# A change to a kernel

A Trainium2 kernel in Tile for eight cores. Each change is traced through the code before it is run; then its result is given, and at the end why.

## The inputs

From the reference program:

~~~python
kernel_name = 'mk_adaln_d1_jaxref_r8_ee359a'
~~~

The reference program's inputs, by name, type and shape, before any split over the cores:

~~~text
L0_attn_x: bfloat16 [4, 256, 512]
L0_attn_Wq: bfloat16 [512, 512]
L0_attn_Wk: bfloat16 [512, 128]
L0_attn_Wv: bfloat16 [512, 128]
L0_attn_Wo: bfloat16 [512, 512]
L0_ffn_w12: bfloat16 [1024, 512]
L0_ffn_b12: bfloat16 [1024]
L0_ffn_w3: bfloat16 [512, 512]
L0_ffn_b3: bfloat16 [512]
L0_c: bfloat16 [4, 512]
L0_wmod: bfloat16 [512, 3072]
~~~

## The kernel

This version passes the check below.

~~~python
import numpy as np
import ml_dtypes
import concourse.bass as bass
from concourse import mybir
from concourse.libnrt import (
    TRN2_NUM_CORES_PER_NODE,
    PhysicalAddress,
    get_dma_mask_from_physical,
    logical_to_physical_core_id,
)
A = mybir.ActivationFunctionType
O = mybir.AluOpType
BF = mybir.dt.bfloat16
F32 = mybir.dt.float32
CORES = ("core_a", "core_b", "hbm")
GROUPS = [list(range(8))]
def input_shard_spec():
    return {
        "L0_attn_x": (("core_a", "core_b"), None, None),
        "L0_ffn_w12": (CORES, None),
        "L0_ffn_w3": (CORES, None),
        "L0_wmod": (None, CORES),
    }
def _consts():
    inv = 1.0 / 10000.0 ** (np.arange(0, 16, 2) / 16.0)
    rot = np.zeros((128, 128), np.float32)
    for j in range(4):
        b = 32 * j
        for r in range(8):
            for a, c in ((r, r), (r + 24, r), (r + 8, r + 8), (r + 16, r + 8),
                         (r + 8, r + 16), (r + 16, r + 16), (r, r + 24), (r + 24, r + 24)):
                rot[b + a, b + c] = 1.0
    perm = np.zeros((2, 128, 256), np.float32)
    rest = np.zeros((2, 128, 256 + 128 + 128), np.float32)
    for h in range(2):
        order = [np.arange(64) + 64 * blk for blk in (h, 1 - h, 3 - h, 2 + h)]
        t0 = np.concatenate(order[:2])
        t1 = np.concatenate(order[2:])
        tok = np.concatenate([t0, t1])
        ang = tok[None, :] * inv[:, None]
        cos, sin = np.cos(ang), np.sin(ang)
        rest[h, :, 0:256] = np.tile(np.concatenate([cos, cos, sin, -sin], 0), (4, 1))
        for k, t in enumerate((t0, t1)):
            perm[h, t - 128 * k, 128 * k + np.arange(128)] = 1.0
            rest[h, :, 256 + 64 * k:320 + 64 * k] = t[:, None] <= t[None, :64]
        rest[h, :, 384:512] = rot
    return perm.astype(ml_dtypes.bfloat16), rest.astype(ml_dtypes.bfloat16)
def kernel(tc, ins, outs):
    E = mybir.EngineType
    with (
        tc.sbuf_pool(name="sb", bufs=1) as sb,
        tc.psum_pool(name="ps", bufs=1) as ps,
        tc.manual_schedule(engines={E.PE, E.Activation, E.DVE, E.Pool, E.SP}),
    ):
        _body(tc, ins, outs, sb, ps)
def _body(tc, ins, outs, sb, ps):
    nc = tc.nc
    E = mybir.EngineType
    pe, dve, act, pool, sp = nc.tensor, nc.vector, nc.scalar, nc.gpsimd, nc.sync
    ins = {k: v[tuple(slice(None) for _ in v.shape)] for k, v in ins.items()}
    x, out = ins["L0_attn_x"], outs[0][:, :, :]
    cperm, crest = _consts()
    cperm = nc.inline_tensor(cperm, name="adaln_perm")
    crest = nc.inline_tensor(crest, name="adaln_rest")
    def T(name, shape, dt=BF, **kw):
        return sb.tile(shape, dt, name=name, **kw)
    def S(name, dt=F32):
        return ps.tile([128, 2, 512 if dt is F32 else 1024], dt, tag="S", bufs=2, name=name)
    def OB(name, shape, dt=F32):
        return ps.tile(list(shape), dt, tag="o", bufs=2, name=name)
    def TB(name, shape, dt=F32):
        return ps.tile(list(shape), dt, tag="t", bufs=2, name=name)
    ones = T("ones", [128, 512])
    onef = T("onef", [128, 1], F32)
    eps = T("eps", [128, 1], F32)
    vz = T("vz", [128, 2, 8, 48])
    oz = T("oz", [128, 48])
    every = [T(f"every{b}", [128, 7, 512]) for b in range(1)]
    ident = T("ident", [128, 128])
    sel = T("sel", [8, 8, 128])
    c16 = T("c16", [16, 128])
    wm = T("wm", [128, 4, 384])
    xt = [T(f"x{k}", [128, 512]) for k in range(2)]
    pmt = T("pmt", [128, 256])
    cst = T("cst", [128, 512])
    wk = T("wk", [128, 4, 128])
    wv = T("wv", [128, 4, 128])
    wq = [T(f"wq{s}", [128, 4, 256]) for s in range(2)]
    wo = T("wo", [128, 4, 512])
    w12s = T("w12s", [128, 512])
    w3s = T("w3s", [64, 512])
    b12 = T("b12", [1, 1024])
    b3 = T("b3", [1, 512])
    kp = "(c p) f -> p c f"
    wmd = ins["L0_wmod"].rearrange(kp, p=128)
    wqd = ins["L0_attn_Wq"].rearrange(kp, p=128)
    sp.dma_start(out=c16[:], in_=ins["L0_c"].rearrange("b (c p) -> (b c) p", p=128))
    sp.dma_start(out=xt[0][:], in_=x[0, 0:128, :])
    sp.dma_start(out=xt[1][:], in_=x[0, 128:256, :])
    sp.dma_start(out=wm[:, 0:2], in_=wmd[:, 0:2])
    sp.dma_start(out=wm[:, 2:4], in_=wmd[:, 2:4])
    sp.dma_start(out=wk[:], in_=ins["L0_attn_Wk"].rearrange(kp, p=128))
    sp.dma_start(out=wq[0][:], in_=wqd[:, :, 0:256])
    act.preload_act_table_set("exp_and_others")
    pid = act.partition_id()
    h01 = pid % 2
    act.dma_start(out=pmt[:], in_=cperm[bass.ds(h01, 1), :, :].rearrange("o p f -> (o p) f"))
    rope = cst[:, 0:256]
    mask = [cst[:, 256:320], cst[:, 320:384]]
    rotP = cst[:, 384:512]
    perm = [pmt[:, 0:128], pmt[:, 128:256]]
    dve.memset(ones[:], 1.0)
    pool.affine_select(out=ident[:], in_=ones[:, 0:128], pattern=[[-1, 128]], compare_op=O.is_equal,
                       fill=0.0, base=0, channel_multiplier=1)
    pool.memset(eps[:], 1e-5)
    pool.memset(onef[:], 1.0)
    pool.memset(vz[:], 0.0)
    pool.memset(oz[:], 0.0)
    pool.memset(oz[:, 16:32], 1.0)
    pool.tensor_copy(sel[:], ident[0:8, 0:8].unsqueeze(2).to_broadcast([8, 8, 128]))
    early = S("early")
    def warm(n, cols=512):
        for _ in range(n):
            pe.matmul(early[:, 0, 0:cols], ones[:, 0:128], ones[:, 0:cols], start=True, stop=True)
    warm(4)
    th = T("th", [16, 128], F32)
    sc16 = T("sc16", [16, 128])
    sct = T("sct", [128, 4, 4])
    act.activation(th[:], c16[:], A.Tanh, scale=0.5)
    act.preload_act_table_set("natural_log_exp_and_others")
    dve.scalar_tensor_tensor(sc16[:], th[:], 1.0, c16[:], op0=O.add, op1=O.mult)
    pct = TB("pct", (128, 16), BF)
    pe.transpose(pct[:], sc16[:], ident[0:16, 0:16])
    mv = [T(f"mv{k}", [128, 2], F32) for k in range(3)]
    rs = [T(f"rs{k}", [128, 1], F32) for k in range(3)]
    hn = [T(f"hn{k}", [128, 512]) for k in range(2)]
    def stats(k, srcs):
        st = T(f"st{k}", [128, len(srcs), 6], F32)
        for i, src in enumerate(srcs):
            dve.bn_stats(st[:, i, :], src)
        dve.bn_aggr(mv[k][:], st[:].rearrange("p n s -> p (n s)"))
    def rstd(k):
        act.activation(rs[k][:], mv[k][:, 1:2], A.Ln, bias=eps[:, 0:1])
        act.activation(rs[k][:], rs[k][:], A.Exp, scale=-0.5)
    def norm_x(k):
        dve.tensor_scalar(hn[k][:], xt[k][:], mv[k][:, 0:1], rs[k][:, 0:1], op0=O.subtract, op1=O.mult)
    stats(0, [xt[0][:]])
    dve.tensor_copy(sct[:], pct[:].rearrange("p (b c) -> p c b", b=4))
    rstd(0)
    stats(1, [xt[1][:]])
    norm_x(0)
    warm(3)
    pm = TB("pm", (128, 3, 4))
    def pm_mm(k):
        for j in range(3):
            pe.matmul(pm[:, j, :], wm[:, k, 128 * j:128 * (j + 1)], sct[:, k, :], start=k == 0 and j == 0, stop=k == 3,
                      skip_group_check=True)
    pm_mm(0)
    pm_mm(1)
    warm(1)
    pm_mm(2)
    pm_mm(3)
    act.activation(rs[1][:], mv[1][:, 1:2], A.Ln, bias=eps[:, 0:1])
    msend = T("msend", [128, 8, 3], F32)
    for h in range(2):
        act.activation(msend[:].rearrange("p (b h) j -> p b h j", h=2)[:, :, h, :],
                       pm[:].rearrange("p j b -> p b j"), A.Copy, scale=0.5)
    act.activation(rs[1][:], rs[1][:], A.Exp, scale=-0.5)
    norm_x(1)
    act.copy(wq[1][0:1, 0, 0:1], msend[0:1, 0, 0:1])
    act.dma_start(out=cst[:], in_=crest[bass.ds(h01, 1), :, :].rearrange("o p f -> (o p) f"))
    sp.dma_start(out=wq[1][:], in_=wqd[:, :, 256:512])
    sp.dma_start(out=wv[:], in_=ins["L0_attn_Wv"].rearrange(kp, p=128))
    sp.dma_start(out=w12s[:], in_=ins["L0_ffn_w12"])
    sp.dma_start(out=w3s[:], in_=ins["L0_ffn_w3"])
    wod = ins["L0_attn_Wo"].rearrange("(s a i d) f -> s i a d f", s=2, a=8, i=2, d=16)
    for s in range(2):
        for i in range(2):
            sp.dma_start(out=wo[:, 2 * s + i, :], in_=wod[s, i])
    sp.dma_start(out=b12[:], in_=ins["L0_ffn_b12"].unsqueeze(0))
    sp.dma_start(out=b3[:], in_=ins["L0_ffn_b3"].unsqueeze(0))
    modr = T("modr", [128, 8, 3], F32)
    with tc.collective(replica_groups=GROUPS, shared_outs=[modr[:]], sems=1) as cc:
        (recv,) = cc.sems
        inc = cc.remote_dma_broadcast_einops(modr[:], msend[:], remote_sem=recv, rearrange="R p S f -> S p R f")
        cc.wait_inc(recv, inc, acquire=[modr[:]])
    mod = modr[:].rearrange("p r j -> p (r j)")
    sa, ca, ga, sb_, cb, gb = (mod[:, 4 * i:4 * i + 4] for i in range(6))
    wk2 = T("wk2", [128, 4, 8, 2, 16])
    wq2 = T("wq2", [128, 4, 2, 4, 4, 2, 16])
    wk5 = wk[:].rearrange("p c (g d) -> p c g d", g=8)
    wq6 = [w[:].rearrange("p c (j i d) -> p c i j d", j=4, i=4) for w in wq]
    wkd = wk2[:].rearrange("p c (s j) a d -> p c s (j a d)", s=2)
    wqd_ = wq2[:].rearrange("p c s i j a d -> p c s i (j a d)")
    def dupq(eng, c, s):
        eng.tensor_copy(wq2[:, c, s], wq6[s][:, c].unsqueeze(3).to_broadcast([128, 4, 4, 2, 16]))
    phT = [OB("phT", (128, 2, 256), BF) for _ in range(2)]
    phf = [phT[f // 2][:, f % 2, :] for f in range(4)]
    for k in range(2):
        for f in range(4):
            pe.transpose(phf[f][:, 128 * k:128 * (k + 1)], hn[k][:, 128 * f:128 * (f + 1)], perm[k])
        warm(1, 256)
    warm(1, 256)
    ca1 = T("ca1", [128, 4], F32)
    hT = T("hT", [128, 4, 256])
    dve.tensor_scalar(ca1[:], ca, 1.0, None, op0=O.add)
    cb1 = T("cb1", [128, 4], F32)
    sg = T("sg", [128, 2, 4], F32)
    ab = T("ab", [128, 2, 4], F32)
    gc = T("gc", [128, 8])
    gT = T("gT", [8, 128])
    gbc = []
    gab = mod.rearrange("p (k f) -> p k f", f=4)[:, 2:6:3, :]
    def mod_h(eng, f):
        if eng is act:
            act.activation(hT[:, f, :], phf[f], A.Identity, scale=ca1[:, f:f + 1], bias=sa[:, f:f + 1])
        else:
            dve.tensor_scalar(hT[:, f, :], phf[f], ca1[:, f:f + 1], sa[:, f:f + 1], op0=O.mult, op1=O.add)
    def gate_rows(n):
        pg = TB("pg", (128, 512))
        for f in range(4):
            pe.matmul(pg[:, 128 * f:128 * (f + 1)], sel[:, 4 * n + f, :], gT[:], start=True, stop=True)
        g = T(f"gbc{n}", [128, 512])
        act.copy(g[:], pg[:])
        gbc.append(g)
    mod_h(dve, 0)
    mod_h(act, 2)
    mod_h(dve, 1)
    mod_h(act, 3)
    dve.tensor_copy(wk2[:], wk5.unsqueeze(3).to_broadcast([128, 4, 8, 2, 16]))
    dve.tensor_scalar(sg[:], gab, 0.0, 0.5, op0=O.is_ge, op1=O.subtract)
    dve.tensor_tensor(ab[:], gab, sg[:], op=O.mult)
    dve.scalar_tensor_tensor(gc[:].rearrange("p (k f) -> p k f", k=2), ab[:], 0.125, sg[:], op0=O.max, op1=O.mult)
    pgt = TB("pgt", (8, 128), BF)
    pe.transpose(pgt[:], gc[:], ident[:])
    dve.tensor_scalar(gT[:], pgt[:], 4.0, None, op0=O.mult)
    gate_rows(0)
    gate_rows(1)
    dupq(pool, 1, 0)
    dupq(pool, 3, 0)
    pool.tensor_scalar(cb1[:], cb, 1.0, None, op0=O.add)
    dupq(dve, 0, 0)
    dupq(dve, 2, 0)
    kcs = T("kcs", [128, 2, 256])
    krT = T("krT", [128, 2, 256])
    qT = [T(f"qT{s}", [128, 4, 128]) for s in range(2)]
    qown = hT[:].rearrange("p c (k t) -> p c k t", k=2)[:, :, :, 0:64]
    rq = rope.rearrange("p (k t) -> p k t", k=2)[:, :, 0:64].unsqueeze(1).to_broadcast([128, 2, 2, 64])
    pk = [None, None]
    pq = [[None, None], [None, None]]
    forder = (0, 2, 1, 3)
    zorder = (0, 1, 2, 3)
    def k_mm(s):
        pk[s] = OB("pk", (128, 256))
        for n, c in enumerate(forder):
            pe.matmul(pk[s][:], wkd[:, c, s], hT[:, c, :], start=n == 0, stop=n == 3)
    def k_rope(s):
        dve.tensor_tensor(kcs[:, s, :], pk[s][:], rope, op=O.mult)
    def k_rot(s):
        pr = OB("pr", (128, 256))
        pe.matmul(pr[:], rotP, kcs[:, s, :], start=True, stop=True)
        if s:
            dve.tensor_copy(krT[:, s, :], pr[:])
        else:
            act.copy(krT[:, s, :], pr[:])
    def q_mm(s, b, ap):
        for i in range(2):
            for n, c in enumerate(forder):
                pe.matmul(ap[:, 128 * i:128 * i + 128].rearrange("p (k t) -> p k t", k=2), wqd_[:, c, s, 2 * b + i],
                          qown[:, c], start=n == 0, stop=n == 3)
        pq[s][b] = ap
    def q_rope(s, b):
        dve.tensor_tensor(qT[s][:, 2 * b:2 * b + 2, :].rearrange("p i (k t) -> p i k t", k=2),
                          pq[s][b].rearrange("p (i k t) -> p i k t", i=2, k=2), rq, op=O.mult)
    k_mm(0)
    k_rope(0)
    pqa = S("pqa")
    q_mm(0, 0, pqa[:, 0, 0:256])
    q_rope(0, 0)
    q_mm(0, 1, early[:, 1, 0:256])
    q_rope(0, 1)
    k_rot(0)
    k_mm(1)
    k_rope(1)
    et = {}
    oT = T("oT", [128, 2, 256])
    oL = [None, None]
    lnl = T("lnl", [128, 2, 256], F32)
    def scores0(u):
        s, j0 = divmod(2 * u, 4)
        t0 = S("t0")
        for d in range(2):
            j = j0 + d
            r = slice(32 * j, 32 * j + 32)
            pe.matmul(t0[:, d, :], krT[r, s, 0:128], qT[s][r], start=True, stop=True, tile_position=(32 * j, 0))
        e0 = T("e0", [128, 8, 128], bufs=4)
        act.activation(e0[:].rearrange("p (d i) t -> p d (i t)", d=2), t0[:], A.Exp, scale=0.25)
        et[u] = [e0]
    def scores1(u):
        s, j0 = divmod(2 * u, 4)
        t1 = [TB("t1", (128, 256)) for _ in range(2)]
        for d in range(2):
            j = j0 + d
            r = slice(32 * j, 32 * j + 32)
            pe.matmul(t1[d][:], krT[r, s, 128:256], qT[s][r, :, 64:128], start=True, stop=True,
                      tile_position=(32 * j, 0))
        e1 = T("e1", [128, 8, 64], bufs=4)
        for d in range(2):
            act.activation(e1[:, 4 * d:4 * d + 4, :].rearrange("p i t -> p (i t)"), t1[d][:], A.Exp, scale=0.25)
        et[u].append(e1)
    def mask0(u):
        e0 = et[u][0]
        dve.tensor_tensor(e0[:, :, 0:64], e0[:, :, 0:64], mask[0].unsqueeze(1).to_broadcast([128, 8, 64]), op=O.mult)
    def mask1(u):
        e1 = et[u][1]
        dve.tensor_tensor(e1[:], e1[:], mask[1].unsqueeze(1).to_broadcast([128, 8, 64]), op=O.mult)
    def pvs(u):
        e0, e1 = et[u]
        s, j0 = divmod(2 * u, 4)
        if oL[s] is None:
            oL[s] = OB("oL", (128, 2, 256))
        for kt in range(2):
            for hh in range(2):
                z = slice(16 - 16 * hh, 48 - 16 * hh)
                for w in range(2):
                    for d in range(2):
                        j = j0 + d
                        o = oL[s][32 * j:32 * j + 32, w, :].rearrange("p (i q) -> p i q", i=2)
                        i0 = 4 * d + 2 * hh
                        rhs = e1[:, i0:i0 + 2, :] if kt else e0[:, i0:i0 + 2, :]
                        lhsT = oz[:, z] if w else vz[:, kt, 4 * s + j, z]
                        pe.matmul(o[:, :, 64:128] if kt else o, lhsT, rhs, start=kt == 0 and hh == 0 and w == 0,
                                  stop=kt == 1 and hh == 1, tile_position=(0, 32 * j), skip_group_check=True)
    def norm(s):
        rl = T("rl", [128, 256], F32, bufs=2)
        act.activation(lnl[:, s, :], oL[s][:, 1, :], A.Ln)
        for i in range(2):
            c = slice(128 * i, 128 * i + 128)
            act.activation(rl[:, c], lnl[:, s, c], A.Exp, scale=-1.0)
            dve.tensor_tensor(oT[:, s, c], oL[s][:, 0, c], rl[:, c], op=O.mult)
    wog = T("wog", [128, 4, 512])
    w3g = T("w3g", [128, 4, 512])
    b3g = T("b3g", [1, 512])
    for c in range(2):
        dupq(pool, c, 1)
    scores0(0)
    dupq(dve, 2, 1)
    dupq(dve, 3, 1)
    scores1(0)
    scores0(1)
    k_rot(1)
    pv = OB("pv", (128, 2, 128))
    for k in range(2):
        for c in range(4):
            pe.matmul(pv[:, k, :], hT[:, c, 128 * k:128 * (k + 1)], wv[:, c, :], start=c == 0, stop=c == 3)
    dve.tensor_copy(vz[:, :, :, 16:32], pv[:].rearrange("p k (g d) -> p k g d", g=8))
    pq1 = [OB("pq1", (128, 256)) for _ in range(2)]
    q_mm(1, 0, pq1[0][:])
    q_mm(1, 1, pq1[1][:])
    mask0(0)
    q_rope(1, 0)
    q_rope(1, 1)
    scores1(1)
    pw = OB("pw", (128, 768), BF)
    for c in range(4):
        pe.transpose(pw[:, 128 * c:128 * (c + 1)], w12s[:, 128 * c:128 * (c + 1)], ident[:])
    for c in range(4):
        pe.transpose(pw[:, 512 + 64 * c:512 + 64 * (c + 1)], w3s[:, 128 * c:128 * (c + 1)], ident[0:64, 0:64])
    for c in range(2):
        pool.tensor_tensor(wog[:, c, :], wo[:, c, :], gbc[0][:], op=O.mult)
    dve.tensor_tensor(b3g[:], b3[:], gbc[1][0:1, :], op=O.mult)
    wsend = T("wsend", [128, 768])
    mask1(0)
    scores0(2)
    dve.tensor_copy(wsend[:], pw[:])
    scores1(2)
    mask0(1)
    pvs(0)
    mask1(1)
    scores0(3)
    wall = T("wall", [128, 8, 768])
    with tc.collective(replica_groups=GROUPS, shared_outs=[wall[:]], sems=1) as cc:
        (recv,) = cc.sems
        inc = cc.remote_dma_broadcast_einops(wall[:], wsend[:], remote_sem=recv, repeat="R p f -> S p R f")
        cc.wait_inc(recv, inc, acquire=[wall[:]])
    w12T = wall[:, :, 0:512].rearrange("p r (c m) -> p r c m", c=4)
    w3T = wall[:, :, 512:768].rearrange("p r (c n) -> p r c n", c=4)
    for c in range(2, 4):
        pool.tensor_tensor(wog[:, c, :], wo[:, c, :], gbc[0][:], op=O.mult)
    pool.memset(every[0][:], 0.0)
    def w3_gate(eng, c):
        eng.tensor_tensor(w3g[:, c, :].rearrange("p (r n) -> p r n", r=8), w3T[:, :, c, :],
                          gbc[1][:].rearrange("p (r n) -> p r n", r=8), op=O.mult)
    w3_gate(pool, 0)
    w3_gate(pool, 1)
    pvs(1)
    mask0(2)
    scores1(3)
    mask1(2)
    px = [TB("px", (128, 256)) for _ in range(2)]
    def x_mm(px):
        for b in range(2):
            pe.matmul(px[b][0:64, :], perm[0][:, 0:64], xt[0][:, 256 * b:256 * (b + 1)], start=True, stop=False,
                      skip_group_check=True)
            pe.matmul(px[b][64:128, :], perm[1][:, 0:64], xt[1][:, 256 * b:256 * (b + 1)], start=True, stop=False,
                      skip_group_check=True)
    def wo_mm(px, c, stop=False):
        for b in range(2):
            pe.matmul(px[b][:], oT[:, c // 2, 128 * (c % 2):128 * (c % 2) + 128], wog[:, c, 256 * b:256 * (b + 1)],
                      start=False, stop=stop, skip_group_check=True)
    pvs(2)
    mask0(3)
    mask1(3)
    norm(0)
    x_mm(px)
    pvs(3)
    wo_mm(px, 0)
    wo_mm(px, 1)
    norm(1)
    wo_mm(px, 2)
    wo_mm(px, 3, True)
    w3_gate(dve, 2)
    okc = T("okc", [128, 1], F32)
    bad = T("bad", [1, 1], mybir.dt.int32)
    def check():
        sq = T("sq", [128, 512], F32)
        flat = lnl[:].rearrange("p s q -> p (s q)")
        dve.tensor_tensor(sq[:], flat, flat, op=O.mult)
        dve.tensor_scalar(sq[:], sq[:], 3600.0, 0.0, op0=O.is_le, op1=O.add, accum_out=okc[:])
    def check_sum():
        pc = OB("pc", (1, 1))
        pe.matmul(pc[:], okc[:], onef[:], start=True, stop=True)
        dve.tensor_scalar(bad[:], pc[:], 65536.0, None, op0=O.not_equal)
    def safe_attention():
        pmx = TB("pmx", (128, 128), BF)
        nm = T("nm", [128, 256], F32)
        pe.transpose(pmx[:], cst[:, 256:384], ident[:])
        dve.memset(nm[0:64, 128:256], -1e30)
        dve.memset(nm[64:128, 0:128], 0.0)
        dve.tensor_scalar(nm[0:64, 0:128], pmx[0:64, :], 1.0, 1e30, op0=O.subtract, op1=O.mult)
        dve.tensor_scalar(nm[64:128, 128:256], pmx[64:128, :], 1.0, 1e30, op0=O.subtract, op1=O.mult)
        on = T("on", [128, 2, 2, 4, 2, 16])
        for h in range(32):
            s, j, hh, ii = h // 16, h // 4 % 4, h // 2 % 2, h % 2
            r = slice(32 * j, 32 * j + 32)
            p = S("psafe")
            pe.matmul(p[:, 0, 0:256], qT[s][r, h % 4, :], krT[r, s, :], start=True, stop=True,
                      tile_position=(32 * j, 0))
            sm = T("sm", [128, 256], F32, bufs=2)
            mx = T("mx", [128, 1], F32, bufs=2)
            ls = T("ls", [128, 1], F32, bufs=2)
            es = T("es", [128, 256], bufs=2)
            eT = T("eT", [128, 2, 128], bufs=2)
            dve.tensor_tensor(sm[:], p[:, 0, 0:256], nm[:], op=O.add)
            dve.reduce_max(mx[:], sm[:], axis=mybir.AxisListType.X)
            dve.tensor_scalar(mx[:], mx[:], -0.25, None, op0=O.mult)
            act.activation(es[:], sm[:], A.Exp, scale=0.25, bias=mx[:, 0:1], accum_out=ls[:])
            pT = TB("pT", (128, 2, 128), BF)
            for kt in range(2):
                pe.transpose(pT[:, kt, :], es[:, 128 * kt:128 * kt + 128], ident[:])
            dve.tensor_copy(eT[:], pT[:])
            po = OB("po", (128, 16))
            for kt in range(2):
                pe.matmul(po[:], eT[:, kt, :], vz[:, kt, 4 * s + j, 16:32], start=kt == 0, stop=kt == 1)
            dve.reciprocal(ls[:], ls[:])
            dve.tensor_scalar(on[:, s, ii, j, hh, :], po[:], ls[:, 0:1], None, op0=O.mult)
        for s in range(2):
            for ii in range(2):
                pT = TB("pT", (128, 2, 128), BF)
                pe.transpose(pT[:, 0, :], on[:, s, ii].rearrange("p j h d -> p (j h d)"), ident[:])
                dve.tensor_copy(oT[:, s, 128 * ii:128 * ii + 128], pT[:, 0, :])
    res = T("res", [128, 512])
    def rest(px, guarded):
        pz = [S("pz") for _ in range(2)]
        def warm2(n, cols=512):
            for _ in range(n):
                pe.matmul(pz[0][:, 0, 0:cols], ones[:, 0:128], ones[:, 0:cols], start=True, stop=True)
        warm2(5)
        h2 = T("h2", [128, 512])
        stats(2, [px[b][:] for b in range(2)])
        nm2 = T("nm2", [128, 1], F32)
        act.activation(rs[2][:], mv[2][:, 1:2], A.Ln, bias=eps[:, 0:1])
        act.activation(rs[2][:], rs[2][:], A.Exp, scale=-0.5)
        h2T = T("h2T", [128, 4, 128])
        if guarded:
            w3_gate(dve, 3)
        dve.scalar_tensor_tensor(nm2[:], mv[2][:, 0:1], -1.0, rs[2][:], op0=O.mult, op1=O.mult)
        dve.tensor_scalar(h2[:, 0:256], px[0][:], mv[2][:, 0:1], rs[2][:, 0:1], op0=O.subtract, op1=O.mult)
        act.activation(h2[:, 256:512], px[1][:], A.Identity, scale=rs[2][:, 0:1], bias=nm2[:, 0:1])
        act.preload_act_table(A.Silu)
        ph2 = [OB("ph2", (128, 2, 128), BF) for _ in range(2)]
        pf2 = [ph2[f // 2][:, f % 2, :] for f in range(4)]
        def zreg(r):
            return pz[(r % 4) // 2][:, r // 4, 128 * (r % 2):128 * (r % 2) + 128]
        def z_mm(r, c, stop):
            pe.matmul(zreg(r), w12T[:, r, c, :], h2T[:, c, :], start=False, stop=stop, skip_group_check=True)
        for r in range(8):
            pe.matmul(zreg(r), b12[0:1, 128 * r:128 * (r + 1)], ones[0:1, 0:128], start=r % 2 == 0, stop=False,
                      skip_group_check=True)
        for f in range(4):
            pe.transpose(pf2[f], h2[:, 128 * f:128 * (f + 1)], ident[:])
        for f in zorder:
            if f == 9:
                act.activation(h2T[:, f, :], pf2[f], A.Identity, scale=cb1[:, f:f + 1], bias=sb_[:, f:f + 1])
            else:
                dve.tensor_scalar(h2T[:, f, :], pf2[f], cb1[:, f:f + 1], sb_[:, f:f + 1], op0=O.mult, op1=O.add)
        if guarded:
            check()
        x4T = T("x4T", [128, 4, 128])
        rorder = (0, 1, 4, 5, 2, 3, 6, 7)
        for c in zorder[:2]:
            for r in rorder:
                z_mm(r, c, False)
        for a in range(2):
            for r in rorder[4 * a:4 * a + 4]:
                for c in zorder[2:]:
                    z_mm(r, c, c == 3)
            sil = T("sil", [128, 256], F32, bufs=2)
            act.activation(sil[:], pz[a][:, 0, 0:256], A.Silu)
            if guarded and a == 1:
                check_sum()
            dve.tensor_tensor(x4T[:, 2 * a:2 * a + 2, :].rearrange("p u q -> p (u q)"), pz[a][:, 1, 0:256], sil[:],
                              op=O.mult)
        for b in range(2):
            pe.matmul(px[b][:], ones[0:1, 0:128], b3g[:, 256 * b:256 * b + 256], start=False, stop=False,
                      skip_group_check=True)
        flag = None
        if guarded:
            flag = nc.values_load(bad[0:1, 0:1], engines=[E.PE, E.Activation, E.DVE], min_val=0, max_val=1)
        for a in range(2):
            for b in range(2):
                for c in (2 * a, 2 * a + 1):
                    pe.matmul(px[b][:], x4T[:, c, :], w3g[:, c, 256 * b:256 * b + 256], start=False, stop=c == 3,
                              skip_group_check=True)
        act.copy(res[:, 0:256], px[0][:])
        dve.tensor_copy(res[:, 256:512], px[1][:])
        return flag
    flag = rest(px, True)
    with tc.If(flag > 0):
        safe_attention()
        px = [TB("px", (128, 256)) for _ in range(2)]
        x_mm(px)
        for c in range(4):
            wo_mm(px, c, c == 3)
        rest(px, False)
    full = slice(0, 512)
    pieces = [(n, full if n else slice(256 * b, 256 * b + 256), slice(32 * n, 32 * n + 32))
              for n in range(4) for b in range(1 if n else 2)]
    with tc.collective(replica_groups=GROUPS, shared_outs=[e[:] for e in every], sems=4) as cc:
        recv = cc.sems
        for arm in tc.SwitchCoreId([E.Pool], n=2 * TRN2_NUM_CORES_PER_NODE):
            rank = arm.logical % 8
            root = logical_to_physical_core_id(arm.logical - rank, arm.node_id_4, trn_type="TRN2")
            if rank:
                pa = PhysicalAddress.from_phys(root)
                mask_e = get_dma_mask_from_physical(arm.pa.phys, root)
                for n, c, p in pieces:
                    cc.remote_dma(every[0][p, rank - 1, c], res[p, c], remote_sem=recv[n], pid=pa.pnc,
                                  routing_id=pa.rid, dma_engine_mask=mask_e)
            else:
                cc.wait_entry_barrier(synchronizes=[])
                total = 0
                for r in range(1, 8):
                    src = logical_to_physical_core_id(arm.logical + r, arm.node_id_4, trn_type="TRN2")
                    total += bin(get_dma_mask_from_physical(src, root)).count("1")
                for n in range(4):
                    cc.wait_inc(recv[n], total if n else 2 * total, acquire=[every[0][32 * n:32 * n + 32]])
    act.dma_start(out=out[0, 0:64, :], in_=res[0:64, :])
    act.dma_start(out=out[0, 192:256, :], in_=res[64:128, :])
    for n in range(4):
        p = slice(32 * n, 32 * n + 32)
        r0 = 64 + 32 * n
        r1 = 32 * n + (128 if n > 1 else 0)
        sp.dma_start(out=out[:, r0:r0 + 32, :].rearrange("b p f -> p b f"), in_=every[0][p, 0:7:2, :])
        act.dma_start(out=out[1:4, r1:r1 + 32, :].rearrange("b p f -> p b f"), in_=every[0][p, 1:7:2, :])
~~~

## The check

Each version is built for the chip and then run in the instruction-level simulator with its race detector on. The run must end, and the outputs must be finite and agree with the reference within bounds. A version can fail by a data race, a semaphore race, a deadlock, NaN or inf, wrong values, a read of memory that it has not written, or a refusal by the build. The simulator fills memory that was never written with NaN and refuses most reads of bytes that still belong to an earlier tile. Tile gives a tile its slot at its first write; tiles of one tag take their slots in the order in which the code first writes them, while other ready work may be reordered; a deadlock over slots is found when the kernel is built.

## Change 1, to the kernel above

~~~diff
--- before.py
+++ after.py
@@ -99,12 +99,11 @@
     sp.dma_start(out=xt[1][:], in_=x[0, 128:256, :])
     sp.dma_start(out=wm[:, 0:2], in_=wmd[:, 0:2])
     sp.dma_start(out=wm[:, 2:4], in_=wmd[:, 2:4])
-    sp.dma_start(out=wk[:], in_=ins["L0_attn_Wk"].rearrange(kp, p=128))
+    pid = sp.partition_id()
+    h01 = pid % 2
+    sp.dma_start(out=pmt[:], in_=cperm[bass.ds(h01, 1), :, :].rearrange("o p f -> (o p) f"))
     sp.dma_start(out=wq[0][:], in_=wqd[:, :, 0:256])
     act.preload_act_table_set("exp_and_others")
-    pid = act.partition_id()
-    h01 = pid % 2
-    act.dma_start(out=pmt[:], in_=cperm[bass.ds(h01, 1), :, :].rearrange("o p f -> (o p) f"))
     rope = cst[:, 0:256]
     mask = [cst[:, 256:320], cst[:, 320:384]]
     rotP = cst[:, 384:512]
@@ -128,6 +127,7 @@
     sct = T("sct", [128, 4, 4])
     act.activation(th[:], c16[:], A.Tanh, scale=0.5)
     act.preload_act_table_set("natural_log_exp_and_others")
+    act.dma_start(out=wk[:], in_=ins["L0_attn_Wk"].rearrange(kp, p=128))
     dve.scalar_tensor_tensor(sc16[:], th[:], 1.0, c16[:], op0=O.add, op1=O.mult)
     pct = TB("pct", (128, 16), BF)
     pe.transpose(pct[:], sc16[:], ident[0:16, 0:16])
@@ -161,14 +161,17 @@
     pm_mm(2)
     pm_mm(3)
     act.activation(rs[1][:], mv[1][:, 1:2], A.Ln, bias=eps[:, 0:1])
+    wk2 = T("wk2", [128, 4, 8, 2, 16])
+    wk5 = wk[:].rearrange("p c (g d) -> p c g d", g=8)
     msend = T("msend", [128, 8, 3], F32)
     for h in range(2):
         act.activation(msend[:].rearrange("p (b h) j -> p b h j", h=2)[:, :, h, :],
                        pm[:].rearrange("p j b -> p b j"), A.Copy, scale=0.5)
     act.activation(rs[1][:], rs[1][:], A.Exp, scale=-0.5)
     norm_x(1)
-    act.copy(wq[1][0:1, 0, 0:1], msend[0:1, 0, 0:1])
-    act.dma_start(out=cst[:], in_=crest[bass.ds(h01, 1), :, :].rearrange("o p f -> (o p) f"))
+    dve.tensor_copy(wk2[:], wk5.unsqueeze(3).to_broadcast([128, 4, 8, 2, 16]))
+    act.copy(cst[0:1, 0:1], msend[0:1, 0, 0:1])
+    sp.dma_start(out=cst[:], in_=crest[bass.ds(h01, 1), :, :].rearrange("o p f -> (o p) f"))
     sp.dma_start(out=wq[1][:], in_=wqd[:, :, 256:512])
     sp.dma_start(out=wv[:], in_=ins["L0_attn_Wv"].rearrange(kp, p=128))
     sp.dma_start(out=w12s[:], in_=ins["L0_ffn_w12"])
@@ -186,9 +189,7 @@
         cc.wait_inc(recv, inc, acquire=[modr[:]])
     mod = modr[:].rearrange("p r j -> p (r j)")
     sa, ca, ga, sb_, cb, gb = (mod[:, 4 * i:4 * i + 4] for i in range(6))
-    wk2 = T("wk2", [128, 4, 8, 2, 16])
     wq2 = T("wq2", [128, 4, 2, 4, 4, 2, 16])
-    wk5 = wk[:].rearrange("p c (g d) -> p c g d", g=8)
     wq6 = [w[:].rearrange("p c (j i d) -> p c i j d", j=4, i=4) for w in wq]
     wkd = wk2[:].rearrange("p c (s j) a d -> p c s (j a d)", s=2)
     wqd_ = wq2[:].rearrange("p c s i j a d -> p c s i (j a d)")
@@ -227,20 +228,14 @@
     mod_h(act, 2)
     mod_h(dve, 1)
     mod_h(act, 3)
-    dve.tensor_copy(wk2[:], wk5.unsqueeze(3).to_broadcast([128, 4, 8, 2, 16]))
+    dupq(pool, 1, 0)
+    pool.tensor_scalar(cb1[:], cb, 1.0, None, op0=O.add)
     dve.tensor_scalar(sg[:], gab, 0.0, 0.5, op0=O.is_ge, op1=O.subtract)
+    dupq(dve, 0, 0)
     dve.tensor_tensor(ab[:], gab, sg[:], op=O.mult)
+    dupq(dve, 2, 0)
     dve.scalar_tensor_tensor(gc[:].rearrange("p (k f) -> p k f", k=2), ab[:], 0.125, sg[:], op0=O.max, op1=O.mult)
-    pgt = TB("pgt", (8, 128), BF)
-    pe.transpose(pgt[:], gc[:], ident[:])
-    dve.tensor_scalar(gT[:], pgt[:], 4.0, None, op0=O.mult)
-    gate_rows(0)
-    gate_rows(1)
-    dupq(pool, 1, 0)
     dupq(pool, 3, 0)
-    pool.tensor_scalar(cb1[:], cb, 1.0, None, op0=O.add)
-    dupq(dve, 0, 0)
-    dupq(dve, 2, 0)
     kcs = T("kcs", [128, 2, 256])
     krT = T("krT", [128, 2, 256])
     qT = [T(f"qT{s}", [128, 4, 128]) for s in range(2)]
@@ -275,13 +270,18 @@
     k_mm(0)
     k_rope(0)
     pqa = S("pqa")
+    pgt = TB("pgt", (8, 128), BF)
+    pe.transpose(pgt[:], gc[:], ident[:])
+    dve.tensor_scalar(gT[:], pgt[:], 4.0, None, op0=O.mult)
     q_mm(0, 0, pqa[:, 0, 0:256])
     q_rope(0, 0)
+    gate_rows(0)
     q_mm(0, 1, early[:, 1, 0:256])
     q_rope(0, 1)
     k_rot(0)
     k_mm(1)
     k_rope(1)
+    gate_rows(1)
     et = {}
     oT = T("oT", [128, 2, 256])
     oL = [None, None]
~~~

### Trace

1. The hunks, in diff order.
 - Hunk 1: `wk`'s load leaves SP. `pid`/`h01` and the `pmt` load move from Activation to SP.
 - Hunk 2: `wk`'s load is issued on Activation, after the second table preload.
 - Hunk 3: `wk2`, `wk5` and the `wk2` copy move ahead of the first collective. The gating copy targets `cst[0:1, 0:1]` instead of `wq[1]`, and the `cst` load moves to SP.
 - Hunk 4: the old `wk2`/`wk5` definitions go.
 - Hunk 5: the `dupq` copies interleave with the gate arithmetic; `pgt`, `gT` and `gate_rows` leave.
 - Hunk 6: `pgt`, `gT` and both `gate_rows` return around the first K/Q work (PSUM tags "t", "o", "S").

2. Does a register value cross engines? `pid = sp.partition_id()` gives `h01`, used by `sp.dma_start(out=pmt[:], ...)` and `sp.dma_start(out=cst[:], ...)`. Both users are on SP. No printed line uses `pid` or `h01` on Activation any more; the last collective uses `arm.logical`. The Trainium skill gives SP as one of the two hardware-descriptor issuers, so these plain bf16-to-bf16 copies are legal there. Indices are 0 or 1 into size 2.

3. Who writes `wk` before the new early read? `act.dma_start(out=wk[:], ...)` precedes `dve.tensor_copy(wk2[:], wk5...)` in the code, and Tile tracks that read-after-write. Activation reaches the DMA after `act.activation(th[:], c16[:], A.Tanh, ...)`, which needs only `c16` from SP. `wk2` has shape [128,4,8,2,16]; `wk5` has [128,4,8,16] with an axis inserted at 3, so the shapes match. `wkd`, defined later, still finds `wk2`. Closed.

4. Can the gate on `cst` lose its write or block? `act.copy(cst[0:1, 0:1], msend[0:1, 0, 0:1])` is a legal SBUF fp32-to-bf16 write of one element. The full `cst` load follows it as a tracked write-after-write, so SP waits for Activation. Activation at that point needs `msend`, hence `pm`, hence `wm` and `sct`; the `wm` loads are earlier on SP. No cycle. The load overwrites the dummy element, and `k_rope(0)` reads `rope` as a later consumer. `wq[1]` loses its dummy writer, but its own DMA writes all of it before `dupq(pool, c, 1)`. SP's later loads remain behind the gated one.

5. DVE around the new early copy: `norm_x(1)` waits for `rs[1]`'s Exp on Activation, then the `wk2` copy runs, then `ca1` after the collective. Activation needs nothing from that copy. Could it delay `msend`? No, `msend` is Activation reading `pm`.

6. Gate values: `sg`, `dupq(dve,0,0)`, `ab`, `dupq(dve,2,0)`, `gc`. The dup copies write only `wq2`, so each of `ab` and `gc` still follows its inputs. On Pool: `dupq(1,0)`, `cb1`, `dupq(3,0)`. All four c of `wq2[:, :, 0]` are written in the code before `q_mm(0, 0, ...)`.

7. Slots of tag "t", two buffers, in order of first write: `pct` slot 0, `pm` slot 1, `pgt` slot 0 (after `sct` copied `pct`), `pg` for 0 in slot 1 (after `msend` read `pm`), `pg` for 1 in slot 0 (after `gT`), then the two `t1` of `scores1(0)` after the two `act.copy(g[:], pg[:])`. The order is unchanged from before. Tag "o": `phT` twice, `pk`, `pr`, `pk`, `pr`. The second `pk` needs `k_rope(0)`, and the second `pr` needs the `krT` copy of the first. Tag "S": `early`, `pqa`, `t0`, unchanged.

8. Do the in-order queues cycle? PE: `k_mm(0)`, `pgt`, `q_mm(0,0)`, gate 0, `q_mm(0,1)`, `k_rot(0)`, `k_mm(1)`, gate 1. DVE: ..., `gc`, `k_rope(0)`, `gT`, `q_rope(0,0)`, `q_rope(0,1)`, `k_rope(1)`.
 - `pgt` needs `gc`, ahead of `k_rope(0)`. `gT` needs `pgt`, ahead of `q_mm(0,0)`. Gate 0 needs `gT`, already passed. `k_rot(0)` needs `k_rope(0)`.
 - Activation: `mod_h` 2 and 3, copy of gate 0, `krT` copy, copy of gate 1, then the score Exp. Gate 1 is issued on PE before `scores0(0)`, so the orders agree. No cycle.

9. Does an interleaved matmul break an accumulation? `pgt` and `pg` start between completed groups: `k_mm(0)` stops at n == 3 and each `q_mm` i-group ends before the gate. The Trainium skill says `first_mm` clears the bits only of its own 2 KiB bank and written quadrants; live tiles hold separate banks. `early[:, 1]` is apart from the warm-up bank `early[:, 0]`.

10. Later users: `gbc[0]` is appended before `gbc[1]`, and both before `wog`, `b3g` and `w3_gate`. `cb1` comes before `rest`. Collective lines and their semaphores are untouched, and no tile is added, so space does not grow.

11. Every suspicion closed. The riskiest new access is the SP load of `cst` after Activation's dummy write; it is closed by the tracked overlap and by `msend` depending only on earlier SP loads. What remains is an unseen builder rule on SP's partition id. The forecast is a pass.

Verdict before the run: it passes the check (chance of passing: 90 in 100).

### Result

The version passed the check.

## Why change 1 passed

A near version deadlocked:

~~~text
concourse.bass_interp.DeadlockException: Deadlock detected!
Tile gbc0_287 (needed by I-288, InstTensorCopy from kernel.py::225) is waiting for a slot of tag 'gbc0' (without tag= or offset=, a tile's tag is its name) of pool 'sb' (bufs=1); all of that tag's slots are held by gbc0_249.
If the tiles on a line above must be live at the same time, raise bufs= for their tag or give some of them another tag.
Core 0, ins I-300, InstTensorCopy from kernel.py::261 deadlocked waiting for instruction I-288, InstTensorCopy from kernel.py::225 to start in instruction I-300
[cut]
~~~

From that version to this one:

~~~diff
--- before.py
+++ after.py
@@ -229,5 +229,4 @@
     mod_h(dve, 1)
     mod_h(act, 3)
-    gate_rows(0)
     dupq(pool, 1, 0)
     pool.tensor_scalar(cb1[:], cb, 1.0, None, op0=O.add)
~~~

The moved gate block could most easily have broken the in-order queues or a slot. The code holds it right: `gate_rows(0)` and `gate_rows(1)` are called once each, after `dve.tensor_scalar(gT[:], ...)` is issued, so `T(f"gbc{n}", ...)` makes one tile under each of the names `gbc0` and `gbc1`.

The near version kept one more `gate_rows(0)` after `mod_h(act, 3)`. In pool `sb` (bufs=1) a tile's tag is its name, as the message states. Its second `gbc0` therefore waits for the slot that `gbc0_249` holds. `gbc0_249` is `gbc[0]`, and its last readers are the later Pool lines `pool.tensor_tensor(wog[:, c, :], wo[:, c, :], gbc[0][:], op=O.mult)`. The second write, `act.copy(g[:], pg[:])`, stands before them in the code, on Activation.

The last `wog` lines are issued after the second collective, which sends `wsend`. Its `wait_inc` only declares a count and holds no engine; what keeps those lines back is the send, which waits for `wsend` and stands in Pool's queue, as the `E.Pool` arms of the last collective suggest. On DVE `wsend` stands behind `mask0(0)`, which needs an Exp that Activation issues after the stuck copy; `b3g` also reads the second `gbc0` as `gbc[1]`. That closes the cycle. Counted from the hunk headers, line 225 is `act.copy(g[:], pg[:])` and line 261 is `act.copy(krT[:, s, :], pr[:])`: I-288 is the second gate copy, and I-300 the `krT` copy in `k_rot(0)`, held behind it on Activation.

The extra call would also read `gT` before anything writes it; not run, since the build stopped first.

On a chip. No chip run of this version is shown, and a pass in the simulator leaves that open.

The trace in hindsight. The forecast was right. Steps 7, 8 and 10 decided it: the order of the PSUM tags, the PE, DVE and Activation queues, and `gbc[0]` appended before `gbc[1]`. Step 7 followed slots of tags "t", "o" and "S" but not the SBUF slot of `gbc0`, where the near version failed; step 10 gives the append order without saying that each name is made once. Step 11 named the `cst` load as riskiest and left a guess about an unseen builder rule on SP's partition id; the pass settles that for build and simulator.

To carry over. When a change moves a helper that creates a tile named after its argument in a bufs=1 pool, count its calls per name: a second call whose write precedes the first tile's last reader in in-order queues can deadlock over the slot. Check too that the helper's inputs are written before its new place.
